# Gated linear attention layer with ternary feed-forward weights, slab by slab

A Trainium2 kernel in raw Bass for eight cores, and a series of changes to it. Each change is traced through the code, then its result is given.

Each core works on 8 slabs of 512 rows, and every phase of a slab is cut into weight units that pass through three ring buffers, with three early V units in `firsts`. The gpsimd queue casts fp32 weights into a buffer the first times a unit is needed (counted by RC), sync stores kept bf16 copies to scratch (WB) and later loads them back (RL). TensorE projects, transposes and accumulates in PSUM, while VectorE and ScalarE empty the banks and compute statistics, decays and activations. `Count` objects order the engines: `of` gives the value that an event has in a first emission of the same program, or 1 if the event never occurs. A ring buffer is refilled only after TD shows that the unit three turns earlier is finished and, if that unit is kept, after its WB store.

## The inputs

The reference program's inputs, by name, type and shape, before any split over the cores:

~~~text
L0_attn_x: float32 [16, 2048, 2048]
L0_attn_Wq: float32 [2048, 2048]
L0_attn_Wk: float32 [2048, 2048]
L0_attn_Wv: float32 [2048, 2048]
L0_attn_Wg: float32 [2048, 2048]
L0_attn_Wo: float32 [2048, 2048]
L0_attn_gamma: float32 [2048]
L0_attn_beta: float32 [2048]
L0_ffn_weight: float32 [2048, 2048]
~~~

## The kernel

This version passes the check below. Parts that the changes do not touch are left out, as marked.

~~~python
import numpy as np
import ml_dtypes
import contextlib
import concourse.bass as bass
import concourse.mybir as mybir
from concourse.bass_utils import run_bass_kernel_spmd
F32 = mybir.dt.float32
F16 = mybir.dt.float16
BF16 = mybir.dt.bfloat16
U16 = mybir.dt.uint16
ALU = mybir.AluOpType
ACTF = mybir.ActivationFunctionType
AX = mybir.AxisListType
D = 2048
NB = 16
H = 16
SEQ = 2
L = 2048
TPS = 4
SLAB = 512
MAGIC = 1536.0
NCORES = 8
class Count:
    def __init__(self, handle, known):
        self.h = handle
        self.n = 0
        self.known = known
        self.at = {}
    def up(self, *name, by=1):
        self.n += by
        self.at[name] = self.n
        return self.h, by
    def note(self, *name):
        self.at[name] = self.n
    def of(self, *name):
        return self.h, max(1, self.known.get(name, 1))
    def own(self):
        return self.h, max(1, self.n)
def emit(SEQ, L, known):
    NSLAB = L // SLAB
    NSL = SEQ * NSLAB
    nc = bass.Bass("TRN2", target_bir_lowering=False)
    dx = nc.dram_tensor("x", [SEQ * L, D], F32, kind="ExternalInput").ap()
    dwh = nc.dram_tensor("wh", [H, 128, NB * 384], F32, kind="ExternalInput").ap()
    dwv = nc.dram_tensor("wv", [4, 128, NB * 512], F32, kind="ExternalInput").ap()
    dwo = nc.dram_tensor("wo", [4, 128, NB * 512], F32, kind="ExternalInput").ap()
    dfw = nc.dram_tensor("fw", [4, 128, NB * 512], F32, kind="ExternalInput").ap()
    dgam = nc.dram_tensor("gamma", [128, NB], F32, kind="ExternalInput").ap()
    dbet = nc.dram_tensor("beta", [128, NB], F32, kind="ExternalInput").ap()
    dident = nc.dram_tensor("ident", [128, 128], BF16, kind="ExternalInput").ap()
    didenh = nc.dram_tensor("idenh", [128, 128], F16, kind="ExternalInput").ap()
    dcaus = nc.dram_tensor("caus", [128, 128], U16, kind="ExternalInput").ap()
    drest = nc.dram_tensor("rest", [128, SLAB], BF16, kind="ExternalInput").ap()
    dout = nc.dram_tensor("out", [SEQ * L, D], F32, kind="ExternalOutput").ap()
    s_h = nc.dram_tensor("s_h", [H, 128, NB * 384], BF16, kind="Internal").ap()
    s_v = nc.dram_tensor("s_v", [4, 128, NB * 512], BF16, kind="Internal").ap()
    s_o = nc.dram_tensor("s_o", [4, 128, NB * 512], BF16, kind="Internal").ap()
    s_f = nc.dram_tensor("s_f", [4, 128, NB * 512], BF16, kind="Internal").ap()
    xrows = dx.rearrange("(n p) d -> n p d", p=128)
    orows = dout.rearrange("(n p) d -> n p d", p=128)
    units = []
    unit_of = {}
    phases = []
    def add_phase(phase, blocks):
        phases.append(phase)
        for b in blocks:
            unit_of[phase, b] = len(units)
            units.append((phase, b))
    add_phase(("P1", 0), range(4))
    add_phase(("V", 0), range(4))
    for g in range(NSL - 1):
        add_phase(("H", g), range(H))
        add_phase(("P1", g + 1), range(4))
        add_phase(("P4", g), range(4))
        add_phase(("V", g + 1), range(4))
        if g + 2 < NSL:
            add_phase(("P5", g), range(4))
    add_phase(("H", NSL - 1), range(H))
    add_phase(("P5", NSL - 2), range(3))
    add_phase(("P4", NSL - 1), range(4))
    add_phase(("P6", NSL - 2), (3,))
    add_phase(("P5", NSL - 1), range(4))
    NU = len(units)
    PLAIN = {"V": (dwv, s_v), "H": (dwh, s_h), "P4": (dwo, s_o)}
    def late(h):
        return 1 if h % 4 == 3 else 0
    def is_cast(n):
        (kind, g), b = units[n]
        return kind in PLAIN and (g == 0 or (kind == "H" and g == late(b) == 1))
    def is_kept(n):
        (kind, g), b = units[n]
        if kind == "P1":
            return g == 0
        if kind == "H":
            return g == late(b)
        return kind in PLAIN and g == 0
    def kept_at(n):
        (kind, g), b = units[n]
        if kind == "H":
            return unit_of[("H", late(b)), b]
        return unit_of[(kind if kind in PLAIN else "P1", 0), b]
    aside = [unit_of[("V", 0), b] for b in (1, 2, 3)]
    turns = [n for n in range(NU) if n not in aside]
    turn_of = {n: i for i, n in enumerate(turns)}
    def ring_before(n):
        i = turn_of[n]
        return turns[i - 3] if i >= 3 else None
    def groups(phase):
        if phase[0] == "H":
            return 48
        if phase[0] == "P6":
            return 4
        return 12 if phase == ("P5", NSL - 2) else 16
    def col(phase, k):
        return 3 if phase[0] == "P6" else k // TPS
    base = {}
    total = 0
    for phase in phases:
        base[phase] = total
        total += groups(phase)
    counts = {}
    with contextlib.ExitStack() as ctx:
        def psum(name, shp, dt):
            return ctx.enter_context(nc.psum_tensor(name, shp, dt))
        def count(name):
            c = Count(ctx.enter_context(nc.semaphore(name)), known.get(name, {}))
            counts[name] = c
            return c
        bottom = (nc.sbuf_base + 63) // 64 * 64
        top = bottom
        def sb(name, cols, dt, width):
            nonlocal top
            t = nc.alloc_sbuf_tensor_at(name, [128, cols], dt, offset=top)
            top += (cols * width + 31) // 32 * 32
            return t
        ring = [sb(f"ring{i}", 8192, BF16, 2) for i in range(3)]
        xT1 = sb("xT1", 8192, BF16, 2)
        res0 = sb("res0", 8192, BF16, 2)
        nb = sb("nb", 8192, BF16, 2)
        stage_at = top
        xT0 = sb("xT0", 8192, BF16, 2)
        vy = sb("vy", 8192, BF16, 2)
        res1 = sb("res1", 8192, BF16, 2)
        S = [sb(f"S{i}", D, BF16, 2) for i in range(2)]
        qp = sb("qp", 8 * 512, BF16, 2)
        kdT = sb("kdT", 8 * 512, BF16, 2)
        Asb = sb("Asb", 8 * 512, BF16, 2)
        kt = [sb(f"kt{i}", 1024, BF16, 2) for i in range(2)]
        qt = sb("qt", 768, BF16, 2)
        kd = [sb(f"kd{i}", 512, BF16, 2) for i in range(2)]
        lsg = sb("lsg", SLAB, F32, 4)
        Cs = sb("Cs", SLAB, F32, 4)
        Dl = sb("Dl", SLAB, F32, 4)
        E1 = sb("E1", SLAB, BF16, 2)
        E2 = sb("E2", SLAB, BF16, 2)
        top = max(top, stage_at + 3 * 32768)
        ost = sb("ost", 4 * 512, F32, 4)
        sm = sb("sm", 20, F32, 4)
        smx = sb("smx", H * 20, F32, 4)
        ident = sb("ident_s", 128, BF16, 2)
        idenh = sb("idenh_s", 128, F16, 2)
        caus = sb("caus_s", 128, U16, 2)
        rest = sb("rest_s", SLAB, BF16, 2)
        gam = sb("gam", NB, F32, 4)
        bet = sb("bet", NB, F32, 4)
# ... lines 166 to 173 left out
        KINDS = "ALYC"
# ... lines 175 to 184 left out
        cb = {k: sb(f"cb{k}", 4, F32, 4) for k in "AC"}
        co = {k: sb(f"co{k}", 4, F32, 4) for k in "AC"}
        cop = sb("cop", 4, F32, 4)
        assert top <= nc.sbuf_usable_end, (top, nc.sbuf_usable_end)
        fw32 = [nc.alloc_sbuf_tensor_at("fw32_0", [128, 8192], F32, offset=bottom + 16384)]
        for u in range(1, 4):
            fw32.append(nc.alloc_sbuf_tensor_at(f"fw32_{u}", [128, 8192], F32,
                                                offset=stage_at + (u - 1) * 32768))
        first_at = stage_at, stage_at + 3 * 16384, stage_at + 4 * 16384
        firsts = [nc.alloc_sbuf_tensor_at(f"first{i}", [128, 8192], BF16, offset=first_at[i]) for i in range(3)]
        xT = [xT0, xT1]
        res = [res0, res1]
        ostb = ost[:].bitcast(BF16)
        pj = [psum(f"pj{i}", [128, 512], F32) for i in range(3)]
        pA = psum("pA", [128, 512], F32)
        pY = psum("pY", [128, 512], F32)
        pP = psum("pP", [128, 512], F32)
        pT = [psum(f"pT{i}", [128, 1024], BF16) for i in range(2)]
        TD, VD, SD = count("TD"), count("VD"), count("SD")
        CL = count("consts_in")
        FL = [count(f"fw_in{i}") for i in range(16)]
        XL = [[count(f"x_in{i}_{t}") for t in range(TPS)] for i in range(2)]
        RL = [count(f"unit_in{i}") for i in range(3)]
        RC = [count(f"unit_cast{i}") for i in range(6)]
        WB = [count(f"unit_out{i}") for i in range(6)]
        OD = [count(f"out_done{i}") for i in range(4)]
        XE = [count(f"x_early{t}") for t in range(TPS)]
        XT = [count(f"turned{t}") for t in range(TPS)]
        KX = [count(f"keys_turned{i}") for i in range(2)]
        def xTof(g):
            return xT[(g + 1) % 2]
        def xs(g, t):
            return res[g % 2][:, t * D:(t + 1) * D]
        def xe(t):
            return (qp, kdT)[t // 2][:, (t % 2) * D:(t % 2 + 1) * D]
        def nbt(t):
            return nb[:, t * D:(t + 1) * D]
        def bank(phase, k):
            return pj[(base[phase] + k) % 3]
        def emptied(phase, k):
            on_act = phase[0] == "V" or (phase[0] == "H" and k % 3 == 0)
            return (SD if on_act else VD).of("ev", phase, k)
        def place(n):
            return 3 + aside.index(n) if n in aside else turn_of[n] % 3
        def buf(n):
            return firsts[aside.index(n)] if n in aside else ring[turn_of[n] % 3]
        def landed(n):
            return (RC if is_cast(n) else RL)[place(n)].of(n)
        def group_before(phase, k):
            if k >= 3:
                return phase, k - 3
            i = phases.index(phase)
            if i == 0:
                return None
            p = phases[i - 1]
            return p, groups(p) + k - 3
        def step_before(g, hg, t):
            if t > 0:
                return g, hg, t - 1
            if hg > 0:
                return g, hg - 1, 3
            return (g - 1, 3, 3) if g > 0 else None
        def first_tile(g, t):
            return g % NSLAB == 0 and t == 0
        def crossed(kind, g):
            return (kind in "AL" and g >= 2) or (kind == "C" and g < NSL - 1)
        def keys_crossed(g):
            return g > 0
        nb_sets = [("A", 0), ("L", 0)]
        for g in range(NSL):
            nb_sets += [("A", g + 1), ("Y", g), ("L", g + 1), ("C", g)]
        nb_sets = [s for s in nb_sets if s[1] < NSL]
        TA = {12: (0, 1), 13: (2, 3), 14: (4, 5), 15: (6, 7)}
        RAW = {1: ("m0", "x0"), 2: ("n0", "m1"), 3: ("x1",), 4: ("n1",), 5: ("m2",), 6: ("x2",), 7: ("n2",),
               8: ("m3",), 9: ("x3",), 10: ("n3",)}
        def turns_of_y(g, k):
            if g + 1 < NSL:
                return (k - 8,) if k >= 8 else ()
            return (2 * k - 16, 2 * k - 15) if k >= 8 else ()
        def nb_read(kind, g, t):
            i = nb_sets.index((kind, g))
            if i == 0:
                return None
            before = nb_sets[i - 1]
            return XT[t].of(*before) if crossed(*before) else TD.of("turn", *before, 7)
        blk = ctx.enter_context(nc.Block())
        @blk.sync
        def _(e):
            for i in range(16):
                u, q = i // 4, i % 4
                cs = slice(q * 2048, (q + 1) * 2048)
                e.dma_start(out=fw32[u][:, cs], in_=dfw[u][:, cs]).then_inc(*FL[i].up(by=16))
            def store(done, t):
                (kind, g), b = done
                e.wait_ge(*VD.of("ev", (kind, g), (0 if kind == "P6" else b * TPS) + t))
                e.dma_start(out=orows[g * TPS + t][:, b * 512:(b + 1) * 512],
                            in_=ost[:, t * 512:(t + 1) * 512]).then_inc(*OD[t].up(g, b, by=16))
            def cross(kind, g, t):
                e.wait_ge(*VD.of("nb", kind, g, t))
                e.dma_start_transpose(out=xTof(g)[:].rearrange("p (ic s) -> p ic s", s=SLAB)
                                      [:, :, t * 128:(t + 1) * 128], in_=nbt(t)
                                      ).then_inc(*XT[t].up(kind, g, by=16))
            def cross_keys(g, h):
                e.wait_ge(*VD.of("kd", g, h))
                e.wait_ge(*(TD.of("kv", g, h // 4 - 2, 3) if h >= 8 else TD.of("kv", g - 1, h // 4 + 2, 3)))
                e.dma_start_transpose(out=kdT[:, (h % 8) * 512:(h % 8 + 1) * 512].rearrange("p (t c) -> p t c", c=128),
                                      in_=kd[h % 2][:]).then_inc(*KX[h % 2].up(g, h, by=16))
            def crossings(done):
                (kind, g), b = done
                if kind == "H" and crossed("A", g + 1) and 6 <= b <= 9 and g + 1 < NSL:
                    cross("A", g + 1, b - 6)
                if kind == "P1" and crossed("L", g) and b == 3:
                    cross("L", g, 0)
                if kind == "P4" and crossed("L", g + 1) and g + 1 < NSL and b == 0:
                    cross("L", g + 1, 1)
                if kind == "P4" and crossed("L", g + 1) and g + 1 < NSL and b == 1:
                    cross("L", g + 1, 2)
                    cross("L", g + 1, 3)
                if kind == "P4" and crossed("C", g) and b == 3:
                    cross("C", g, 0)
                if kind == "V" and g > 0 and b == 0:
                    cross("C", g - 1, 1)
                if kind == "V" and g > 0 and b == 1:
                    cross("C", g - 1, 2)
                    cross("C", g - 1, 3)
            for n in range(NU + 3):
                done = units[n - 3] if n >= 3 else (("none", 0), 0)
                if done[0][0] in ("P5", "P6"):
                    for t in range(3):
                        store(done, t)
                if done[0][0] == "H" and keys_crossed(done[0][1]):
                    cross_keys(done[0][1], done[1])
                if n < NU:
                    (kind, g), b = units[n]
                    cols = NB * (384 if kind == "H" else 512)
                    scratch = PLAIN[kind][1] if kind in PLAIN else s_f
                    if not is_cast(n) and not is_kept(n):
                        before, kept = ring_before(n), kept_at(n)
                        e.wait_ge(*TD.of("unit", before))
                        if is_kept(before):
                            e.wait_ge(*WB[place(before)].of(before))
                        e.wait_ge(*WB[place(kept)].of(kept))
                        e.dma_start(out=buf(n)[:, 0:cols], in_=scratch[b]).then_inc(*RL[place(n)].up(n, by=16))
                    elif is_kept(n):
                        e.wait_ge(*(VD.of("tern", n, 3) if kind == "P1" else RC[place(n)].of(n)))
                        e.dma_start(out=scratch[b], in_=buf(n)[:, 0:cols]).then_inc(*WB[place(n)].up(n, by=16))
                if done[0][0] in ("P5", "P6"):
                    store(done, 3)
                else:
                    crossings(done)
            for t in range(TPS):
                e.wait_ge(*OD[t].of(NSL - 1, 3))
        @blk.gpsimd
        def _(e):
            def load_x(g):
                for t in range(TPS):
                    e.dma_start(out=xs(g, t), in_=xrows[g * TPS + t]).then_inc(*XL[g % 2][t].up(g, by=16))
            load_x(0)
            e.dma_start(out=ident[:], in_=dident).then_inc(*CL.up(by=16))
            e.dma_start(out=idenh[:], in_=didenh).then_inc(*CL.up(by=16))
            e.dma_start(out=caus[:], in_=dcaus).then_inc(*CL.up(by=16))
            e.dma_start(out=rest[:], in_=drest).then_inc(*CL.up(by=16))
            e.dma_start(out=gam[:], in_=dgam).then_inc(*CL.up(by=16))
            e.dma_start(out=bet[:], in_=dbet).then_inc(*CL.up("all", by=16))
            def cast(n):
                (kind, g), b = units[n]
                cols = NB * (384 if kind == "H" else 512)
                if n in aside:
                    e.wait_ge(*VD.of("tern", aside.index(n) + 1, 3))
                else:
                    before = ring_before(n)
                    e.wait_ge(*TD.of("unit", before))
                    if is_kept(before):
                        e.wait_ge(*WB[place(before)].of(before))
                e.dma_start(out=buf(n)[:, 0:cols], in_=PLAIN[kind][0][b]).then_inc(*RC[place(n)].up(n, by=16))
            cast(aside[0])
            cast(aside[1])
            cast(unit_of[("V", 0), 0])
            cast(aside[2])
            cast(unit_of[("H", 0), 0])
            cast(unit_of[("H", 0), 1])
            load_x(1)
            for h in range(2, H):
                cast(unit_of[("H", 0), h])
            for b in range(4):
                cast(unit_of[("P4", 0), b])
            for g in range(2, NSL + 1):
                if g < NSL:
                    e.wait_ge(*TD.of("Y", g - 2, 3, 3))
                    if g == 2:
                        e.wait_ge(*TD.of("fat", ("P4", 0), 15))
                    for t in range(TPS):
                        e.dma_start(out=xe(t), in_=xrows[g * TPS + t]).then_inc(*XE[t].up(g, by=16))
                    e.wait_ge(*VD.of("ev", ("P5", g - 2), 15))
                    load_x(g)
                if g == 2:
                    for h in range(H):
                        if late(h):
                            cast(unit_of[("H", 1), h])
        @blk.tensor
        def _(e):
            ti = 0
            def turn(kind, g, i):
                nonlocal ti
                half = kind in "AC"
                if i == 0:
                    e.wait_ge(*VD.of("nb", kind, g, 3))
                if ti >= 2:
                    e.wait_ge(*(VD if ti < 10 else SD).of("pT", ti - 2))
                for j in range(2):
                    for t in range(TPS):
                        src = nbt(t)[:, (2 * i + j) * 128:(2 * i + j + 1) * 128]
                        dst = pT[ti % 2][:, (j * 4 + t) * 128:(j * 4 + t + 1) * 128]
                        tr = e.transpose(dst.bitcast(F16) if half else dst,
                                         src.bitcast(F16) if half else src,
                                         idenh[:] if half else ident[:])
                tr.then_inc(*TD.up("turn", kind, g, i))
                ti += 1
            def open_bank(phase, k):
                before = group_before(phase, k)
                if before is not None:
                    e.wait_ge(*emptied(*before))
            def fat(phase, kind, after=None):
                g = phase[1]
                xt = xTof(g)[:].bitcast(F16) if kind in "AC" else xTof(g)[:]
                def block(k, n, ic):
                    t = k % TPS
                    if crossed(kind, g):
                        if k < TPS and ic == 0:
                            e.wait_ge(*XT[t].of(kind, g))
                    elif k == 0 and ic % 2 == 0:
                        e.wait_ge(*(VD if phase == ("P1", 0) else SD).of("xT", kind, g, ic // 2))
                    return e.matmul(bank(phase, k)[:], xt[:, ic * SLAB + t * 128:ic * SLAB + (t + 1) * 128],
                                    buf(n)[:, ic * 512:(ic + 1) * 512], start=ic == 0, stop=ic == NB - 1)
                lead = 0
                if phase == ("P1", 0):
                    for q in range(4):
                        e.wait_ge(*VD.of("tern", 0, q))
                        for lead in range(3):
                            for ic in range(4 * q, 4 * q + 4):
                                mm = block(lead, 0, ic)
                            if q == 3:
                                mm.then_inc(*TD.up("fat", phase, lead))
                    lead = 3
                for k in range(lead, groups(phase)):
                    t = k % TPS
                    n = unit_of[phase, col(phase, k)]
                    if t == 0 and n >= 4:
                        e.wait_ge(*landed(n))
                    open_bank(phase, k)
                    for ic in range(NB):
                        if t == 0 and n < 4 and ic % 4 == 0:
                            e.wait_ge(*VD.of("tern", n, ic // 4))
                        mm = block(k, n, ic)
                    mm.then_inc(*TD.up("fat", phase, k))
                    if t == TPS - 1:
                        TD.note("unit", n)
                    if after is not None:
                        after(k)
            def post(g, h):
                nonlocal ti
                if not keys_crossed(g):
                    e.wait_ge(*VD.of("kd", g, h))
                    e.wait_ge(*SD.of("pT", ti - 2))
                    for t in range(TPS):
                        tr = e.transpose(pT[ti % 2][:, t * 128:(t + 1) * 128],
                                         kd[h % 2][:, t * 128:(t + 1) * 128], ident[:])
                    tr.then_inc(*TD.up("kdT", g, h))
                    ti += 1
                e.wait_ge(*VD.of("qo", g, h))
                if g or h:
                    e.wait_ge(*(VD.of("Asb", g, h - 1) if h else VD.of("Asb", g - 1, H - 1)))
                for t in range(TPS):
                    e.matmul(pA[:, t * 128:(t + 1) * 128], kt[h % 2][:, t * 256:t * 256 + 128],
                             qt[:, t * 192:t * 192 + 128], start=t == 0, stop=False, skip_group_check=True)
# ... lines 460 to 493 left out
            def heads(g):
                phase = ("H", g)
                xt = xTof(g)
                for h in range(H):
                    n = unit_of[phase, h]
                    e.wait_ge(*landed(n))
                    for j in range(3):
# ... lines 501 to 511 left out
                    if h >= 4:
                        step(g, h // 4 - 1, h % 4)
                    if g + 1 < NSL and not crossed("A", g + 1) and h in TA:
                        for i in TA[h]:
                            turn("A", g + 1, i)
            def tail(g, k):
                if k == 1:
                    post(g, H - 1)
                if 2 <= k <= 5:
                    step(g, 3, k - 2)
                for i in turns_of_y(g, k):
                    turn("Y", g, i)
            def after_output(g, k):
                if not crossed("L", g + 1) and 6 <= k < 14:
                    turn("L", g + 1, k - 6)
            def after_last(k):
                if k >= 2:
                    for i in range(4 * k - 8, 4 * k - 4):
                        turn("C", NSL - 1, i)
            e.wait_ge(*CL.of("all"))
            for i in range(8):
                turn("A", 0, i)
                if i == 5:
                    e.wait_ge(*VD.of("acc1"))
                    e.matmul(pA[:, 0:1], onesf[:], acc1[:], start=True, stop=True).then_inc(*TD.up("alpha"))
            fat(("P1", 0), "A")
            for i in range(8):
                turn("L", 0, i)
            fat(("V", 0), "L")
            for g in range(NSL - 1):
                heads(g)
                fat(("P1", g + 1), "A", lambda k, g=g: tail(g, k))
                fat(("P4", g), "Y", lambda k, g=g: after_output(g, k))
                fat(("V", g + 1), "L")
# ... lines 546 to 554 left out
        def _(e):
            def mu4(kind):
                return mv[kind][:].rearrange("p (t c) -> p t c", c=2)[:, :, 0]
            def finish(kind, g, alpha_known=True):
# ... lines 559 to 566 left out
                e.tensor_reduce(hi, mxb[kind][:].rearrange("p (t b) -> p t b", b=4), AX.X, ALU.max
                                ).then_inc(*VD.up())
                e.tensor_reduce(lo, mnb[kind][:].rearrange("p (t b) -> p t b", b=4), AX.X, ALU.min
                                ).then_inc(*VD.up())
                e.wait_ge(*VD.own())
# ... lines 572 to 605 left out
            def normalise(kind, g, src):
                for t in range(TPS):
                    read = nb_read(kind, g, t)
                    if read is not None:
                        e.wait_ge(*read)
                    e.tensor_scalar(nbt(t), src(t), mv[kind][:, 2 * t:2 * t + 1], rs[kind][:, t:t + 1],
                                    ALU.subtract, ALU.mult).then_inc(*VD.up("nb", kind, g, t))
            def moments(kind, src, t, b):
                e.bn_stats(bn[kind][:, (t * 4 + b) * 6:(t * 4 + b + 1) * 6], src[:, b * 512:(b + 1) * 512]
                           ).then_inc(*VD.up())
            def extremes(kind, src, t, b):
                cs = slice(b * 512, (b + 1) * 512)
                c = t * 4 + b
                e.tensor_reduce(mxb[kind][:, c:c + 1], src[:, cs], AX.X, ALU.max).then_inc(*VD.up())
                e.tensor_reduce(mnb[kind][:, c:c + 1], src[:, cs], AX.X, ALU.min).then_inc(*VD.up())
            def raw_moments(src, t):
                for b in range(4):
                    moments("A", src, t, b)
            def raw_maxima(src, t):
                e.tensor_reduce(mxb["A"][:, t * 4:t * 4 + 4], src.rearrange("p (b c) -> p b c", b=4),
                                AX.X, ALU.max).then_inc(*VD.up())
            def raw_minima(src, t):
                e.tensor_reduce(mnb["A"][:, t * 4:t * 4 + 4], src.rearrange("p (b c) -> p b c", b=4),
                                AX.X, ALU.min).then_inc(*VD.up())
            def ternary(u, q):
                cs = slice(q * 2048, (q + 1) * 2048)
                tmp = ostb[:, (q % 2) * 2048:(q % 2 + 1) * 2048]
                e.wait_ge(*SD.of("sign", u, q))
                if u == 3 and q == 0:
                    e.wait_ge(*TD.of("unit", 0))
                    e.wait_ge(*WB[0].of(0))
                e.scalar_tensor_tensor(ring[u % 3][:, cs], fw32[u][:, cs], thrP[:], tmp,
                                       ALU.is_gt, ALU.min).then_inc(*VD.up("tern", u, q))
            def add_in(phase, k, combo):
                b, t = k // TPS, k % TPS
                x = xs(phase[1], t)[:, b * 512:(b + 1) * 512]
                e.wait_ge(*TD.of("fat", phase, k))
                e.scalar_tensor_tensor(x, bank(phase, k)[:], combo(t), x, ALU.mult, ALU.add
                                       ).then_inc(*VD.up("ev", phase, k))
# ... lines 645 to 660 left out
            def keys(g, h):
                p = bank(("H", g), 3 * h + 1)
                k2 = kt[h % 2][:].rearrange("p (t a c) -> p t a c", a=4, c=64)[:, :, 0:4:3, :]
                e.wait_ge(*SD.of("E2", g, h))
                e.wait_ge(*TD.of("proj", g, h, 1))
                e.tensor_tensor(k2, p[:].rearrange("p (t a c) -> p t a c", a=2, c=64),
                                E2[:].rearrange("p (t a c) -> p t a c", a=2, c=64), ALU.mult
                                ).then_inc(*VD.up("ev", ("H", g), 3 * h + 1))
            def decayed_keys(g, h):
                k2 = kt[h % 2][:].rearrange("p (t a c) -> p t a c", a=4, c=64)[:, :, 0:4:3, :]
                e.wait_ge(*SD.of("smx", g, h))
                e.wait_ge(*VD.of("ev", ("H", g), 3 * h + 1))
                if keys_crossed(g) and h >= 2:
                    e.wait_ge(*KX[h % 2].of(g, h - 2))
                f8 = smx[:, h * 20 + 4:h * 20 + 12].rearrange("p (t a) -> p t a", a=2) \
                    .unsqueeze(3).broadcast_to([128, TPS, 2, 64])
                e.tensor_tensor(kd[h % 2][:].rearrange("p (t a c) -> p t a c", a=2, c=64), k2, f8, ALU.mult
                                ).then_inc(*VD.up("kd", g, h))
# ... lines 679 to 696 left out
            def scores(g, h):
                e.wait_ge(*TD.of("A", g, h))
                e.copy_predicated(Asb[:, (h % 8) * 512:(h % 8 + 1) * 512].rearrange("p (t c) -> p t c", c=128),
                                  caus[:].unsqueeze(1).broadcast_to([128, TPS, 128]),
                                  pA[:].rearrange("p (t c) -> p t c", c=128)).then_inc(*VD.up("Asb", g, h))
# ... lines 702 to 714 left out
            def y_moments(g, hg, t):
                e.wait_ge(*SD.of("y", g, hg, t))
                moments("Y", vy[:, t * D:(t + 1) * D], t, hg)
            def y_tile(t):
                return vy[:, t * D:(t + 1) * D]
            def heads(g):
                nxt = g + 1 < NSL
                for h in range(H):
# ... lines 723 to 732 left out
                    if nxt and g == 0 and h in RAW:
                        for piece in RAW[h]:
                            t = int(piece[1])
                            if piece[0] == "m":
                                e.wait_ge(*XL[1][t].of(1))
                                raw_moments(xs(1, t), t)
                            elif piece[0] == "x":
                                raw_maxima(xs(1, t), t)
                            else:
# ... lines 742 to 750 left out
            def tail(g, k):
                if k == 1:
                    scores(g, H - 1)
                if 2 <= k <= 5:
                    state(g, 3, k - 2)
                if k == 2:
                    y_moments(g, 2, 3)
                if 3 <= k <= 6:
                    y_moments(g, 3, k - 3)
                if k == 6:
                    finish("Y", g)
                    normalise("Y", g, y_tile)
            def ffn1(g, after):
                for k in range(16):
                    add_in(("P1", g), k, lambda t: co["A"][:, t:t + 1])
                    after(k)
                    e.wait_ge(*VD.of("ev", ("P1", g), k))
                    moments("L", xs(g, k % TPS), k % TPS, k // TPS)
                finish("L", g)
                normalise("L", g, lambda t: xs(g, t))
# ... lines 771 to 781 left out
            for i in range(8):
                if i == 6:
                    e.wait_ge(*SD.of("abs", 15))
                    e.tensor_reduce(acc1[:], accw[:], AX.X, ALU.add).then_inc(*VD.up("acc1"))
                e.wait_ge(*TD.of("turn", "A", 0, i))
                e.tensor_scalar(xTof(0)[:, i * 1024:(i + 1) * 1024].bitcast(F16), pT[i % 2][:].bitcast(F16),
                                -MAGIC, None, ALU.add).then_inc(*VD.up("pT", i))
# ... lines 789 to 797 left out
            def next_ternary(k):
                if k < 12:
                    ternary(k // 4 + 1, k % 4)
            for k in range(16):
                next_ternary(k)
                add_in(("P1", 0), k, lambda t: co["A"][:, t:t + 1])
                e.wait_ge(*VD.of("ev", ("P1", 0), k))
                moments("L", xs(0, k % TPS), k % TPS, k // TPS)
            finish("L", 0)
            normalise("L", 0, lambda t: xs(0, t))
            e.memset(kt[0][:], 0.0).then_inc(*VD.up())
            e.memset(kt[1][:], 0.0).then_inc(*VD.up())
            e.wait_ge(*TD.of("unit", aside[2]))
            e.wait_ge(*WB[4].of(aside[1]))
            e.wait_ge(*WB[5].of(aside[2]))
            e.memset(Asb[:], 0.0).then_inc(*VD.up("cleared"))
            def output(g):
                for k in range(16):
                    b, t = k // TPS, k % TPS
                    add_in(("P4", g), k, lambda t: 1.0)
                    e.wait_ge(*VD.of("ev", ("P4", g), k))
                    moments("C", xs(g, t), t, b)
                    extremes("C", xs(g, t), t, b)
            def ffn2(phase, combo, after=None):
                g = phase[1]
                for k in range(groups(phase)):
                    b, t = col(phase, k), k % TPS
                    e.wait_ge(*TD.of("fat", phase, k))
                    if b > 0:
                        e.wait_ge(*OD[t].of(g, b - 1))
                    elif g > 0:
                        e.wait_ge(*OD[t].of(g - 1, 3))
                    e.scalar_tensor_tensor(ost[:, t * 512:(t + 1) * 512], bank(phase, k)[:], combo[:, t:t + 1],
# ... lines 831 to 834 left out
            def ahead(g):
                for t in range(TPS):
                    e.wait_ge(*XE[t].of(g))
                    raw_moments(xe(t), t)
                    raw_maxima(xe(t), t)
                    raw_minima(xe(t), t)
# ... lines 841 to 861 left out
        def _(e):
            ti = 8
            def rstd(kind, g):
                e.wait_ge(*VD.of("var", kind, g))
                var = mv[kind][:].rearrange("p (t c) -> p t c", c=2)[:, :, 1]
                e.activation(lnv[kind][:], var, ACTF.Ln, bias=(epsy if kind == "Y" else eps5)[:]
                             ).then_inc(*SD.up())
                e.wait_ge(*SD.own())
                e.activation(rs[kind][:], lnv[kind][:], ACTF.Exp, scale=-0.5).then_inc(*SD.up("rstd", kind, g))
            def turned(kind, g, i):
                nonlocal ti
                dst = xTof(g)
                e.wait_ge(*TD.of("turn", kind, g, i))
                if kind in "AC":
                    e.copy(dst[:, i * 1024:(i + 1) * 1024].bitcast(F16), pT[ti % 2][:].bitcast(F16)
                           ).then_inc(*SD.up("pT", ti))
                elif kind == "L":
                    e.copy(dst[:, i * 1024:(i + 1) * 1024], pT[ti % 2][:]).then_inc(*SD.up("pT", ti))
                else:
# ... lines 881 to 887 left out
            def keys_turned(g, h):
                nonlocal ti
                e.wait_ge(*TD.of("kdT", g, h))
                e.copy(kdT[:, (h % 8) * 512:(h % 8 + 1) * 512], pT[ti % 2][:, 0:512]
                       ).then_inc(*SD.up("pT", ti))
                SD.note("kdT", g, h)
                ti += 1
            def y_out(g, hg, t):
                e.wait_ge(*TD.of("Y", g, hg, t))
                e.copy(vy[:, t * D + hg * 512:t * D + (hg + 1) * 512], pY[:]).then_inc(*SD.up("y", g, hg, t))
            def heads(g):
                for h in range(H):
# ... lines 900 to 913 left out
                    if g == 0 and h == 11:
                        e.wait_ge(*WB[3].of(aside[0]))
                    if h > 0 and not keys_crossed(g):
                        keys_turned(g, h - 1)
                    if h >= 4:
                        y_out(g, h // 4 - 1, h % 4)
                    if g == 0 and NSL > 1 and h == 10:
                        rstd("A", 1)
                    if g + 1 < NSL and not crossed("A", g + 1) and h in TA:
                        for i in TA[h]:
                            turned("A", g + 1, i)
            def tail(g, k):
                if k == 1 and not keys_crossed(g):
                    keys_turned(g, H - 1)
                if 2 <= k <= 5:
                    y_out(g, 3, k - 2)
                if k == 6:
                    rstd("Y", g)
                for i in turns_of_y(g, k):
                    turned("Y", g, i)
            def values(g):
                for k in range(16):
                    b, t = k // TPS, k % TPS
                    e.wait_ge(*TD.of("fat", ("V", g), k))
                    e.copy(vy[:, t * D + b * 512:t * D + (b + 1) * 512], bank(("V", g), k)[:]
                           ).then_inc(*SD.up("ev", ("V", g), k))
# ... lines 940 to 949 left out
            def sign(u, q):
                i = 4 * u + q
                if i >= 2:
                    e.wait_ge(*VD.of("tern", (i - 2) // 4, (i - 2) % 4))
                e.activation(ostb[:, (i % 2) * 2048:(i % 2 + 1) * 2048], fw32[u][:, q * 2048:(q + 1) * 2048],
                             ACTF.Sign, bias=thrP[:]).then_inc(*SD.up("sign", u, q))
# ... lines 956 to 964 left out
            for g in range(NSL - 1):
# ... lines 966 to 968 left out
                rstd("L", g + 1)
                if not crossed("L", g + 1):
                    for i in range(8):
                        turned("L", g + 1, i)
# ... lines 973 to 984 left out
def build_program(SEQ=SEQ, L=L):
    _, known = emit(SEQ, L, {})
    nc, again = emit(SEQ, L, known)
    assert again == known
    return nc
def consts():
    ident = np.eye(128)
    s_i = np.arange(128)[:, None]
    t_i = np.arange(128)[None, :]
    rest = np.ones((128, SLAB), np.float32)
    rest[:, ::128] = 0.0
    return {"ident": ident.astype(ml_dtypes.bfloat16), "idenh": ident.astype(np.float16),
            "caus": (s_i <= t_i).astype(np.uint16), "rest": rest.astype(ml_dtypes.bfloat16)}
def columns(w):
    return np.ascontiguousarray(w.reshape(NB, 128, 4, 512).transpose(2, 1, 0, 3)).reshape(4, 128, NB * 512)
def relayout(m):
    m = dict(m)
    wg, wk, wq = m.pop("wg"), m.pop("wk"), m.pop("wq")
    w3 = np.stack([wg, wk, wq], 0).reshape(3, NB, 128, H, 128)
    m["wh"] = np.ascontiguousarray(w3.transpose(3, 2, 1, 0, 4)).reshape(H, 128, NB * 384)
    for n in ("wv", "wo", "fw"):
        m[n] = columns(m[n])
    for n in ("gamma", "beta"):
        m[n] = np.ascontiguousarray(m[n].reshape(NB, 128).T)
    return m
_NC_CACHE = None
def kernel(L0_attn_x, L0_attn_Wq, L0_attn_Wk, L0_attn_Wv, L0_attn_Wg, L0_attn_Wo,
           L0_attn_gamma, L0_attn_beta, L0_ffn_weight):
    global _NC_CACHE
    if _NC_CACHE is None:
        _NC_CACHE = build_program()
# ... lines 1016 to 1034 left out
~~~

## The check

Each version is built for the chip and then run in the instruction-level simulator with its race detector on. The run must end, and the outputs must be finite and agree with the reference within bounds. A version can fail by a data race (a PSUM bank conflict among them), a semaphore race, a deadlock, NaN or inf, wrong values, a read of memory that it has not written, or a refusal by the build. The simulator fills memory that was never written with NaN and refuses most reads of bytes that still belong to an earlier tile.

## Change 1, to the kernel above

~~~diff
--- before.py
+++ after.py
@@ -83,10 +83,10 @@
     NU = len(units)
     PLAIN = {"V": (dwv, s_v), "H": (dwh, s_h), "P4": (dwo, s_o)}
     def late(h):
-        return 1 if h % 4 == 3 else 0
+        return min((0, 0, 0, 1, 2, 0, 1, 2, 1, 0, 2, 1, 2, 0, 1, 1)[h], NSL - 1)
     def is_cast(n):
         (kind, g), b = units[n]
-        return kind in PLAIN and (g == 0 or (kind == "H" and g == late(b) == 1))
+        return kind in PLAIN and (g <= late(b) if kind == "H" else g == 0)
     def is_kept(n):
         (kind, g), b = units[n]
         if kind == "P1":
@@ -377,10 +377,9 @@
                         e.dma_start(out=xe(t), in_=xrows[g * TPS + t]).then_inc(*XE[t].up(g, by=16))
                     e.wait_ge(*VD.of("ev", ("P5", g - 2), 15))
                     load_x(g)
-                if g == 2:
-                    for h in range(H):
-                        if late(h):
-                            cast(unit_of[("H", 1), h])
+                for h in range(H):
+                    if late(h) >= g - 1:
+                        cast(unit_of[("H", g - 1), h])
         @blk.tensor
         def _(e):
             ti = 0
~~~

The change gives late a table of values from 0 to 2, makes is_cast true for every head unit up to that slab, and has the gpsimd queue cast such heads in each pass of its slab loop. Two things are to be checked: whether cast is issued once for every unit that is_cast names, and whether sync's waits on RC can be met behind gpsimd's wait on ev of P5.

NSL is 8. The table gives 1 to heads 3, 6, 8, 11, 14 and 15, gives 2 to heads 4, 7, 10 and 12, and gives 0 to the other six. `is_cast` names 16 head units in slab 0, ten in slab 1 and four in slab 2, besides four V and four P4 units. The slab-0 units are cast before the loop. Inside it `late(h) >= g - 1` picks ten heads at g = 2, four at g = 3 and none later, so each named unit gets one cast.

DVE raises `ev` of P5 at k = 15 after `OD[t].of(g, b - 1)` with b = 3 and t = 3. Sync issues that store by `store(done, 3)` at the end of the iteration for head 1 of the next slab. Heads 0 and 1 have late 0, so in those iterations sync waits on TD and WB, never on RC. Its first RC wait is at head 3 in slab 1 and at head 4 in slab 2, behind that store. Each cast then needs only TD, and WB if it is kept, of a unit three turns back, which sync or an earlier cast fills, and sync stores, without waiting for this cast or a later one.

Verdict: it passes the check.

Result: the version passed the check.

## Change 2, to the kernel above

~~~diff
--- before.py
+++ after.py
@@ -349,18 +349,18 @@
             def cast(n):
                 (kind, g), b = units[n]
                 cols = NB * (384 if kind == "H" else 512)
-                if n in aside:
-                    e.wait_ge(*VD.of("tern", aside.index(n) + 1, 3))
+                if n == aside[0]:
+                    e.wait_ge(*TD.of("turn", "A", 0, 7))
+                elif n in aside:
+                    e.wait_ge(*VD.of("tern", aside.index(n), 3))
                 else:
                     before = ring_before(n)
                     e.wait_ge(*TD.of("unit", before))
                     if is_kept(before):
                         e.wait_ge(*WB[place(before)].of(before))
                 e.dma_start(out=buf(n)[:, 0:cols], in_=PLAIN[kind][0][b]).then_inc(*RC[place(n)].up(n, by=16))
-            cast(aside[0])
-            cast(aside[1])
-            cast(unit_of[("V", 0), 0])
-            cast(aside[2])
+            for n in aside:
+                cast(n)
             cast(unit_of[("H", 0), 0])
             cast(unit_of[("H", 0), 1])
             load_x(1)
~~~

The change gives the casts of the aside units other waits, each on an earlier event, and replaces the four opening cast calls with a loop over aside. Two things are to be checked: whether each buffer in firsts is written only after the last reads of the fw32 bytes it overlays, and whether RC receives an increment for every unit that is_cast names, V units included.

`firsts[0]` and `fw32[1]` both start at `stage_at`, so the 16384 bytes of the first cover columns 0 to 4095 of the second, its pieces q = 0 and 1. The cast of `aside[0]` waits for `TD.of("turn", "A", 0, 7)`. DVE waits for that same count before its pT copy i = 7, and only later in its FIFO does `next_ternary(0)` issue `ternary(1, 0)`, which reads `fw32[1][:, cs]`. The cast is thus released ahead of that read and no line holds it back. That read, or the one of the same piece by ACT's `sign(1, 0)` before it, meets bytes that belong to `first0`; on a chip it could threshold `wv` values. `aside[1]` errs alike: it waits for `tern` 1, yet `firsts[1]` covers half of `fw32[2]`.

`aside` holds V units 1 to 3, so V unit 0, n = 4, is never cast. PE's `landed(4)` asks RC[1] for 1, and the next cast into ring[1], head 2 of slab 0, waits for TD of unit 4: a circle. PE meets it in `fat(("V", 0), "L")`, behind the P1 groups that need `tern` 1, so the overwritten read comes first.

Verdict: it reads memory that it has not written, or goes out of bounds.

Result: the version read memory that it had not written, or went out of bounds.

~~~text
RuntimeError: Attempt to read data for sbuf tensor fw32_1_118 (id: 81) accessed memory that's potentially conflicting with
  - first0_121 (line 194, 
~~~

## Change 3, on top of change 1

~~~diff
--- before.py
+++ after.py
@@ -83,7 +83,7 @@
     NU = len(units)
     PLAIN = {"V": (dwv, s_v), "H": (dwh, s_h), "P4": (dwo, s_o)}
     def late(h):
-        return min((0, 0, 0, 1, 2, 0, 1, 2, 1, 0, 2, 1, 2, 0, 1, 1)[h], NSL - 1)
+        return min((0, 0, 0, 1, 0, 0, 2, 1, 0, 0, 2, 1, 0, 0, 2, 1)[h], NSL - 1)
     def is_cast(n):
         (kind, g), b = units[n]
         return kind in PLAIN and (g <= late(b) if kind == "H" else g == 0)
~~~

The change replaces the table in late, so that a different set of heads is cast again and kept at slabs 1 and 2. Two things are to be checked: whether a ring buffer is refilled only after its WB store wherever is_kept holds for the unit before, and whether sync's RC wait for a kept head can be met while gpsimd issues its loads and casts in order.

The table gives 1 to heads 3, 7, 11 and 15, and 2 to heads 6, 10 and 14. Within a slab the unit before head h in the same buffer is head h - 3. In slab 1 the casts of 6, 10 and 14 follow kept heads 3, 7 and 11, and the P1 load with b = 2 follows kept head 15. In slab 2 the sync loads of 9 and 13 and the P1 load with b = 1 follow kept heads 6, 10 and 14. `cast` and sync's load both test `is_kept(before)`, so each of these waits on that unit's WB.

Gpsimd enters the casts of slabs 1 and 2 after `ev` of P5 at k = 15, which needs the OD[3] store of b = 2. Sync issues that store in the iteration of head 1, whose late is 0, so no RC wait of that slab precedes it. Sync's first RC waits are at head 3 of slab 1 and head 6 of slab 2. The casts of 3, 6, 7, 10, 11, 14 and 15, issued in that order, each wait for head h - 3, which sync loads or stores without waiting for that cast or a later one.

Verdict: it passes the check.

Result: the version passed the check.

## Change 4, on top of change 3

~~~diff
--- before.py
+++ after.py
@@ -83,10 +83,10 @@
     NU = len(units)
     PLAIN = {"V": (dwv, s_v), "H": (dwh, s_h), "P4": (dwo, s_o)}
     def late(h):
-        return min((0, 0, 0, 1, 0, 0, 2, 1, 0, 0, 2, 1, 0, 0, 2, 1)[h], NSL - 1)
+        return 1 if h % 4 == 3 else 0
     def is_cast(n):
         (kind, g), b = units[n]
-        return kind in PLAIN and (g <= late(b) if kind == "H" else g == 0)
+        return kind in PLAIN and (g == 0 or (kind == "H" and g == late(b) == 1))
     def is_kept(n):
         (kind, g), b = units[n]
         if kind == "P1":
~~~

The change makes late 1 for every fourth head and 0 for the others, and restores the matching is_cast expression, while the gpsimd loop keeps its test of late(h) against g - 1. Two things are to be checked: whether that loop casts exactly the later-slab units that is_cast names, and whether each sync load from s_h waits on the WB store that kept_at gives.

`late` is 1 for heads 3, 7, 11 and 15 and 0 for the other twelve. The chain `g == late(b) == 1` holds only at slab 1 for those four, so `is_cast` names them there and all sixteen heads at slab 0. In the gpsimd loop g = 2 asks for `late(h) >= 1` and picks the same four. From g = 3 to g = 8 it asks for 2 or more and picks none, so no unit is cast twice or missed.

Sync loads from s_h where a unit is neither cast nor kept: the twelve heads in slabs 1 to 7, the four in slabs 2 to 7. `kept_at` gives n = 8 + h or n = 40 + h, always an earlier iteration, so the store has been issued. The next refill of that buffer waits for its WB, so no later store can supply the count in its place.

Sync's first RC wait past slab 0 is at n = 43. The OD[3] store that `ev` of P5 at k = 15 needs is issued at n = 41, so gpsimd is not held.

Verdict: it passes the check.

Result: the version passed the check.

## Change 5, to the kernel above

~~~diff
--- before.py
+++ after.py
@@ -258,6 +258,8 @@
         RAW = {1: ("m0", "x0"), 2: ("n0", "m1"), 3: ("x1",), 4: ("n1",), 5: ("m2",), 6: ("x2",), 7: ("n2",),
                8: ("m3",), 9: ("x3",), 10: ("n3",)}
         def turns_of_y(g, k):
+            if crossed("Y", g):
+                return ()
             if g + 1 < NSL:
                 return (k - 8,) if k >= 8 else ()
             return (2 * k - 16, 2 * k - 15) if k >= 8 else ()
@@ -265,6 +267,8 @@
             i = nb_sets.index((kind, g))
             if i == 0:
                 return None
+            if (kind, g) == ("A", 1):
+                return WB[place(aside[0])].of(aside[0])
             before = nb_sets[i - 1]
             return XT[t].of(*before) if crossed(*before) else TD.of("turn", *before, 7)
         blk = ctx.enter_context(nc.Block())
@@ -293,6 +297,9 @@
                 (kind, g), b = done
                 if kind == "H" and crossed("A", g + 1) and 6 <= b <= 9 and g + 1 < NSL:
                     cross("A", g + 1, b - 6)
+                if kind == "P1" and g > 0 and crossed("Y", g - 1) and b <= 1:
+                    cross("Y", g - 1, 2 * b)
+                    cross("Y", g - 1, 2 * b + 1)
                 if kind == "P1" and crossed("L", g) and b == 3:
                     cross("L", g, 0)
                 if kind == "P4" and crossed("L", g + 1) and g + 1 < NSL and b == 0:
~~~

The change adds branches on crossed("Y", g) to turns_of_y and crossings, and makes nb_read return the WB count of aside[0] for ("A", 1). Two things are to be checked: whether quantise("A", 1) writes nb only after turn("L", 0, 7) has read it, and whether crossed gives Y the same path in turns_of_y, crossings and the waits of fat.

`nb_sets` puts ("A", 1) directly after ("L", 0), and its wait on `turn("L", 0, 7)` is now replaced by WB[3], which says nothing about nb. DVE has another wait, though. Right after `normalise("L", 0, ...)` and two memsets it executes `e.wait_ge(*TD.of("unit", aside[2]))`. PE finishes that unit at k = 15 of `fat(("V", 0), "L")`, after all eight L turns, and the Trainium skill's TensorE page says matmuls complete in program order. The maxima for ("A", 1) are taken in DVE's `heads(0)`, behind that wait in DVE's own order, so its writes to nb follow the last L read. The WB[3] wait is met as well: DVE has already waited for WB[5], and sync issues the store of n = 5 before that of n = 7.

`crossed` is true only for kinds A, L and C, so for Y it is false at every g. `turns_of_y` therefore still yields eight turns, `crossings` moves no Y tile, and `fat` waits on SD `xT`. All three read the same function, so Y stays on the TensorE path throughout.

Verdict: it passes the check.

Result: the version passed the check.
